# A change to a kernel

A Trainium2 kernel in Tile for eight cores. Each change is traced through the code before it is run; then its result is given, and at the end why.

## The inputs

From the reference program:

~~~python
kernel_name = 'mk_xattn_ffn_d1_seqx_r8_a8bc39'
~~~

The reference program's inputs, by name, type and shape, before any split over the cores:

~~~text
x: bfloat16 [8, 128, 256]
ctx_2048: bfloat16 [8, 128, 256]
L0_xattn_Wh: bfloat16 [2, 128, 128]
L0_xattn_wg_w: bfloat16 [256, 256]
L0_xattn_wo_w: bfloat16 [256, 256]
L0_xattn_gn_gamma: bfloat16 [256]
L0_xattn_gn_beta: bfloat16 [256]
L0_ffn_gate_w: bfloat16 [64, 256]
L0_ffn_w_gate_up: bfloat16 [64, 352, 256]
L0_ffn_w_down: bfloat16 [64, 256, 176]
L0_ffn_ws_gate_up: bfloat16 [704, 256]
L0_ffn_ws_down: bfloat16 [256, 352]
~~~

## The kernel

This version passes the check below.

~~~python
import numpy as np
import concourse.bass as bass
from concourse import mybir
BF = mybir.dt.bfloat16
F32 = mybir.dt.float32
ACTF = mybir.ActivationFunctionType
ALU = mybir.AluOpType
AX = mybir.AxisListType
CORES = ("core_a", "core_b", "hbm")
B, S, D, HD, H = 8, 128, 256, 128, 2
SL = 16
FF = 176
SLOTS = 32
CAP = SLOTS
def input_shard_spec():
    return {
        "x": (None, CORES, None),
    }
def _mask_table():
    gam = 1.0 - 2.0 ** (-5.0 - np.arange(H, dtype=np.float64))
    idx = np.arange(S, dtype=np.float64)
    expo = idx[None, :] - idx[:, None]
    d = np.where(expo[None] <= 0, gam[:, None, None] ** expo[None], 0.0)
    dn = d / np.sqrt(d.sum(-1))[:, None, :] / np.sqrt(float(HD))
    m = dn.transpose(2, 0, 1)
    m = m.reshape(S, H, 8, SL).transpose(2, 0, 1, 3).reshape(8 * S, 1, H * SL)
    return np.concatenate([m, -m], axis=1).astype(np.float32)
ET = mybir.EngineType
def kernel(tc, ins, outs):
    nc = tc.nc
    with tc.sbuf_pool(name="sb", bufs=1) as sb, tc.psum_pool(name="ps", bufs=7) as ps, \
            tc.psum_pool(name="psc", bufs=1) as psc:
        with tc.manual_schedule():
            _kernel(nc, tc, ins, outs, sb, ps, psc)
def _kernel(nc, tc, ins, outs, sb, ps, psc):
    out = outs[0]
    x_d, ctx_d = ins["x"], ins["ctx_2048"]
    wh_d, wg_d, wo_d = ins["L0_xattn_Wh"], ins["L0_xattn_wg_w"], ins["L0_xattn_wo_w"]
    gam_d, bet_d = ins["L0_xattn_gn_gamma"], ins["L0_xattn_gn_beta"]
    gate_d = ins["L0_ffn_gate_w"]
    wgu_d, wdn_d = ins["L0_ffn_w_gate_up"], ins["L0_ffn_w_down"]
    wsgu_d, wsdn_d = ins["L0_ffn_ws_gate_up"], ins["L0_ffn_ws_down"]
    mask_d = nc.inline_tensor(_mask_table(), name="decay_mask")
    V, A, P, SP = nc.vector, nc.scalar, nc.gpsimd, nc.sync
    mm = nc.tensor.matmul
    tp = nc.tensor.transpose
    def T(shape, dt, name):
        return sb.tile(shape, dt, name=name)
    def psf(name):
        return ps.tile([128, 512], F32, name=name, tag="bank")
    def psb(name):
        return ps.tile([128, 1024], BF, name=name, tag="bank")
    def pfb(name):
        return ps.tile([128, 1024], BF, name=name, tag="bank")
    def cp(eng, dst, src):
        (A.copy if eng == "A" else V.tensor_copy)(dst, src)
    xall = T([128, 8, D], BF, "xall")
    rall = T([128, 8, 8], BF, "rall")
    z = T([128, 4, 2, 2, D], BF, "z")
    fin = T([128, B, D], BF, "fin")
    xs = T([128, D], BF, "xs")
    kn = [T([128, 4, D], BF, f"kn{i}") for i in range(2)]
    wh = T([128, H, HD], BF, "wh")
    wg = T([128, 2, D], BF, "wg")
    wo = T([128, 2, D], BF, "wo")
    gat2 = T([128, D], BF, "gat2")
    maskt = T([128, 2, H * SL], F32, "maskt")
    na = T([128, 8, D], BF, "na")
    nb = T([128, 8, D], BF, "nb")
    ncc = T([128, 8, D], BF, "ncc")
    dn = [T([128, 4, 2, FF], BF, f"dn{i}") for i in range(2)]
    wsn = T([128, 2, 3, D], BF, "wsn")
    wsd = T([128, 2, 352], BF, "wsd")
    gb = T([128, 2, 2], BF, "gb")
    ident = T([128, 128], BF, "ident")
    ones = T([128, 128], BF, "ones")
    lt = T([128, 128], BF, "lt")
    iot = T([128, SLOTS, 16], BF, "iot")
    sidx = T([128, 2], mybir.dt.int32, "sidx")
    A.dma_start(out=wh[:], in_=wh_d[:, :, :].rearrange("h d e -> d h e"))
    SP.dma_start(out=xs[:], in_=x_d[:, :, :].rearrange("b s d -> (b s) d"))
    SP.dma_start(out=kn[0][:], in_=ctx_d[0:4].rearrange("b t d -> t b d"))
    SP.dma_start(out=kn[1][:], in_=ctx_d[4:8].rearrange("b t d -> t b d"))
    V.memset(ones[:], 1.0)
    zer = T([128, HD], BF, "zer")
    slot = T([128, 2], F32, "slot")
    vone = T([128, 1], BF, "vone")
    eps = T([128, 1], F32, "eps")
    dum = T([128, 1], F32, "dum")
    V.memset(vone[:], 1.0 / D)
    eps3 = T([128, 1], F32, "eps3")
    V.memset(eps[:], 1e-5)
    V.memset(eps3[:], 1e-3)
    V.memset(zer[:], 0.0)
    V.memset(ncc[32:64], 0.0)
    A.activation(dum[:], eps[:], ACTF.Abs_reciprocal_sqrt)
    P.affine_select(ident[:], ones[:], pattern=[[-1, 128]], compare_op=ALU.is_equal, fill=0.0, base=0, channel_multiplier=1)
    P.iota(sidx[:], pattern=[[0, 2]], base=0, channel_multiplier=1)
    P.iota(iot[:], pattern=[[1, SLOTS], [0, 16]], base=1, channel_multiplier=0, allow_small_or_imprecise_dtypes=True)
    P.affine_select(lt[:], ones[:], pattern=[[1, 128]], compare_op=ALU.is_gt, fill=0.0, base=0, channel_multiplier=-1)
    with nc.allow_non_contiguous_dma(reason="512 scalars"):
        P.dma_start(out=gb[:, 0], in_=gam_d[:].rearrange("(c p) -> p c", p=128))
        P.dma_start(out=gb[:, 1], in_=bet_d[:].rearrange("(c p) -> p c", p=128))
    P.dma_start(out=wo[:], in_=wo_d[:, :].rearrange("(c p) n -> p c n", p=128))
    P.dma_start(out=gat2[:], in_=gate_d[:, :].unsqueeze(0).to_broadcast([2, 64, D]))
    pid = nc.sync.partition_id()
    e0 = pid * 8
    SP.dma_start(out=na[:, 0:4], in_=wgu_d[bass.ds(e0, 4), 0:128, :].rearrange("e f h -> f e h"))
    SP.dma_start(out=wg[:], in_=wg_d[:, :].rearrange("(c p) n -> p c n", p=128))
    SP.dma_start(out=maskt[:], in_=mask_d[bass.ds(pid * 128, 128), :, :])
    SP.dma_start(out=na[:, 4:8], in_=wgu_d[bass.ds(e0 + 4, 4), 0:128, :].rearrange("e f h -> f e h"))
    for g in range(2):
        SP.dma_start(out=nb[:, 4 * g:4 * g + 4], in_=wgu_d[bass.ds(e0 + 4 * g, 4), FF:FF + 128, :].rearrange("e f h -> f e h"))
    SP.dma_start(out=ncc[0:48], in_=wgu_d[bass.ds(e0, 8), 128:FF, :].rearrange("e f h -> f e h"))
    SP.dma_start(out=ncc[64:112], in_=wgu_d[bass.ds(e0, 8), FF + 128:2 * FF, :].rearrange("e f h -> f e h"))
    for g in range(2):
        SP.dma_start(out=wsn[:, g, 0:2], in_=wsgu_d[352 * g:352 * g + 256, :].rearrange("(c p) h -> p c h", p=128))
    SP.dma_start(out=wsn[0:96, :, 2], in_=wsgu_d[:, :].rearrange("(g f) h -> f g h", g=2)[256:352])
    SP.dma_start(out=dn[0][:], in_=wdn_d[bass.ds(e0, 4)].rearrange("e (p t) f -> p e t f", t=2))
    a1s = [T([112, 512], BF, f"a1_{q}") for q in range(4)]
    cctx = tc.collective(replica_groups=[list(range(8))], shared_outs=[xall[:], rall[:], z[:], fin[:]], sems=11)
    cc = cctx.__enter__()
    pc = psc.tile([128, 512], F32, name="p_c")
    def warm(n):
        for _ in range(n):
            mm(pc[:, 0:128], ones[:], ones[:], start=True, stop=True)
    wgt = T([128, 8, 2, 384], BF, "wgt")
    wd0 = T([128, 8, D], BF, "wd0")
    wd1 = T([112, 8, D], BF, "wd1")
    wst = T([128, 2, 2, 352], BF, "wst")
    wsdt = T([128, 3, D], BF, "wsdt")
    def p_gu(src, n, lo, c, g):
        def go(eng):
            pp = pfb(f"p_gu{lo}_{c}{g}")
            for i in range(4):
                tp(pp[:, i * n:(i + 1) * n], src[0:n, 4 * g + i, c * 128:(c + 1) * 128], ident[0:n, 0:n])
            ev = lambda eng: cp(eng, wgt[:, 4 * g:4 * g + 4, c, lo:lo + n], pp[:, 0:4 * n].rearrange("p (e f) -> p e f", e=4))
            return ev(eng) if eng else ev
        return go
    def p_dn(q, k):
        def go(eng):
            pp = pfb(f"p_dn{q}{k}")
            lo, n, dst = (0, 128, wd0) if k == 0 else (64, 112, wd1)
            for i in range(4):
                tp(pp[0:n, i * 128:(i + 1) * 128], dn[q // 2][:, 2 * (q % 2) + i // 2, i % 2, lo:lo + n], ident[:])
            cp(eng, dst[:, 2 * q:2 * q + 2], pp[0:n, 0:512].rearrange("p (e f) -> p e f", e=2))
        return go
    CH = ((0, 128), (128, 128), (256, 96))
    def p_ws(c, g):
        def go(eng):
            pp = pfb(f"p_ws{c}{g}")
            for i, (lo, n) in enumerate(CH):
                tp(pp[:, lo:lo + n], wsn[0:n, g, i, c * 128:(c + 1) * 128], ident[0:n, 0:n])
            cp(eng, wst[:, c, g], pp[:, 0:352])
        return go
    def p_wsd(g):
        def go(eng):
            pp = pfb(f"p_wsd{g}")
            n = CH[2 * g][1]
            for i in range(4 - 2 * g):
                lo = CH[2 * g + i // 2][0]
                tp(pp[0:n, i * 128:(i + 1) * 128], wsd[:, i % 2, lo:lo + n], ident[:])
            w = 512 - 256 * g
            cp(eng, wsdt[0:n, 2 * g:2 * g + w // 256], pp[0:n, 0:w].rearrange("p (i f) -> p i f", f=256))
        return go
    prep = [p_gu(na, 128, 0, c, g) for g in range(2) for c in range(2)]
    prep += [p_gu(nb, 128, 128, c, g) for g in range(2) for c in range(2)]
    prep += [p_gu(ncc, 112, 256, c, 0) for c in range(2)]
    prep += [p_dn(0, k) for k in range(2)]
    prep += [p_gu(ncc, 112, 256, c, 1) for c in range(2)]
    prep += [p_ws(c, g) for g in range(2) for c in range(2)]
    prep += [p_dn(1, k) for k in range(2)]
    prep += [p_wsd(g) for g in range(2)]
    prep += [p_dn(q, k) for q in (2, 3) for k in range(2)]
    def fill_mm():
        return prep.pop(0)(None)
    def fill(engs):
        for e in engs:
            if prep:
                prep.pop(0)(e)
    def rstd(name, src, e):
        t = T([128, 1], F32, name)
        A.activation(t[:], src, ACTF.Abs_reciprocal_sqrt, bias=e[:], scale=1.0)
        return t
    def ksplit(q):
        pk = psb(f"p_kt{q}")
        for i in range(4):
            tp(pk[:, i * 128:(i + 1) * 128], kn[q // 2][:, 2 * (q % 2) + i // 2, (i % 2) * 128:(i % 2 + 1) * 128], ident[:])
        return pk
    kt = T([128, B, H, 128], BF, "kt")
    def kcopy(eng, q, pk):
        cp(eng, kt[:, 2 * q:2 * q + 2], pk[:, 0:512].rearrange("p (b h t) -> p b h t", b=2, h=2))
    warm(23)
    p0 = psb("p_wht")
    for h in range(H):
        tp(p0[:, h * 128:(h + 1) * 128], wh[:, h], ident[:])
    wht = T([128, H, HD], BF, "wht")
    st = T([128, 6], F32, "ln1_st")
    V.bn_stats(st[:], xs[:])
    mv = T([128, 2], F32, "ln1_mv")
    V.bn_aggr(mv[:], st[:])
    r = rstd("ln1_r", mv[:, 1:2], eps)
    A.copy(wht[:], p0[:, 0:256].rearrange("p (h e) -> p h e", h=2))
    xn = T([128, D], BF, "xn")
    V.tensor_scalar(xn[:], xs[:], mv[:, 0:1], r[:], op0=ALU.subtract, op1=ALU.mult)
    rs = T([128, H], F32, "rs")
    V.tensor_reduce(rs[:], wh[:], axis=AX.X, op=ALU.add)
    nrs = T([128, H], F32, "nrs")
    V.tensor_single_scalar(nrs[:], rs[:], -1.0 / D, op=ALU.mult)
    p2 = psb("p_xt")
    for h in range(H):
        tp(p2[:, h * 128:(h + 1) * 128], xn[:, h * 128:(h + 1) * 128], ident[:])
    p1 = psf("p_g")
    for h in range(H):
        mm(p1[:, h * 128:(h + 1) * 128], wht[:, h], wht[:, h], start=True, stop=True)
    pk0 = ksplit(0)
    xt = T([128, H, 128], BF, "xt")
    V.tensor_copy(xt[:], p2[:, 0:256].rearrange("p (h e) -> p h e", h=2))
    kcopy("V", 0, pk0)
    wc = T([128, H, D], BF, "wc")
    def wcen(eng, h, g):
        eng.tensor_scalar(wc[:, h, g * HD:(g + 1) * HD], wh[:, h] if g == h else zer[:], nrs[:, h:h + 1], None, op0=ALU.add)
    wcen(P, 0, 0)
    wcen(P, 0, 1)
    wcen(P, 1, 0)
    gbf = T([128, 2], F32, "gbf")
    P.tensor_copy(gbf[:], gb[:, 0])
    gm = T([128, H, HD], BF, "gm")
    A.copy(gm[:], p1[:, 0:256].rearrange("p (h e) -> p h e", h=2))
    pk1 = ksplit(1)
    p3 = psf("p_u")
    for h in range(H):
        mm(p3[:, h * 128:(h + 1) * 128], gm[:, h], xt[:, h], start=True, stop=True)
    pk2 = ksplit(2)
    kcopy("A", 1, pk1)
    pk3 = ksplit(3)
    u = T([128, H, 128], BF, "u")
    V.tensor_copy(u[:], p3[:, 0:256].rearrange("p (h e) -> p h e", h=2))
    kcopy("A", 2, pk2)
    kcopy("V", 3, pk3)
    fill("V")
    p4 = psf("p_s")
    mm(p4[:, 0:H * SL], ident[:], zer[:, 0:H * SL], start=True, stop=False)
    def scores(b0, b1):
        for b in range(b0, b1):
            for h in range(H):
                mm(p4[:, h * SL:(h + 1) * SL], kt[:, b, h], u[:, h, b * SL:(b + 1) * SL], start=False, stop=(b == B - 1 and h == H - 1))
    scores(0, 4)
    p7 = psf("p_w")
    for n in range(2):
        for c in range(2):
            mm(p7[:, n * 128:(n + 1) * 128], wg[:, c, n * 128:(n + 1) * 128], xt[:, c], start=(c == 0), stop=(c == 1))
    scores(4, 8)
    warm(4)
    am = T([128, 2, H * SL], F32, "am")
    V.tensor_tensor(am[:], p4[:, 0:H * SL].unsqueeze(1).to_broadcast([128, 2, H * SL]), maskt[:], op=ALU.mult)
    at = T([128, H * SL], BF, "at")
    V.scalar_tensor_tensor(at[:], am[:, 0], 1.0, am[:, 1], op0=ALU.max, op1=ALU.max)
    wog = T([128, 2, D], BF, "wog")
    for n in range(2):
        A.activation(wog[:, n], wo[:, n], ACTF.Copy, scale=gbf[:, n:n + 1])
    wr = T([128, 2, 128], BF, "wr")
    A.activation(wr[:], p7[:, 0:256].rearrange("p (n t) -> p n t", n=2), ACTF.Relu)
    wob = T([128, 2, D], BF, "wob")
    for n in range(2):
        P.tensor_scalar(wob[:, n], wo[:, n], gb[:, 1, n:n + 1], None, op0=ALU.mult)
    wcen(V, 1, 1)
    fill("V")
    gsum = T([128, 1], F32, "gsum")
    junk = T([128, D], BF, "junk")
    A.activation(junk[:], gat2[:], ACTF.Copy, accum_out=gsum[:])
    p5 = [psf(f"p_z{h}") for h in range(H)]
    for h in range(H):
        for b in range(B):
            mm(p5[h][:, b * SL:(b + 1) * SL], kn[b // 4][:, b % 4, h * 128:(h + 1) * 128], at[:, h * SL:(h + 1) * SL], start=True, stop=True)
    late = fill_mm()
    late2 = fill_mm()
    zt = T([128, H, 128], BF, "zt")
    A.copy(zt[:, 1], p5[1][:, 0:128])
    V.tensor_copy(zt[:, 0], p5[0][:, 0:128])
    gmean = T([128, 1], F32, "gmean")
    V.tensor_single_scalar(gmean[:], gsum[:], 1.0 / D, op=ALU.mult)
    gcen = T([128, D], F32, "gcen")
    V.tensor_scalar(gcen[:], gat2[:], gmean[:], None, op0=ALU.subtract)
    late("A")
    ghl = T([128, D], BF, "ghl")
    P.tensor_copy(ghl[:], gcen[:])
    P.tensor_tensor(ghl[64:128], gcen[64:128], ghl[64:128], op=ALU.subtract)
    p6 = [psf(f"p_o{i}") for i in range(2)]
    for i in range(2):
        for n in range(2):
            for h in range(H):
                mm(p6[i][:, n * 128:(n + 1) * 128], wc[:, h, n * 128:(n + 1) * 128], zt[:, h], start=(h == 0), stop=(h == 1))
    p6v = [p[:, 0:256].rearrange("p (n t) -> p n t", n=2) for p in p6]
    yt = T([128, 2, 128], BF, "yt")
    sq = T([128, 2, 128], BF, "sq")
    A.activation(sq[:], p6v[1], ACTF.Square)
    V.tensor_tensor(yt[:], p6v[0], wr[:], op=ALU.mult)
    late2("V")
    pr = psf("p_wb")
    for c in range(2):
        mm(pr[:, 0:D], wr[:, c], wob[:, c], start=(c == 0), stop=False)
    mm(pr[:, 0:D], ident[:], xs[:], start=False, stop=True)
    xr = T([128, D], F32, "xr")
    A.copy(xr[:], pr[:, 0:D])
    fill("V")
    pv = psf("p_var")
    for c in range(2):
        mm(pv[:, 0:1], sq[:, c], vone[:], start=(c == 0), stop=(c == 1))
    p8 = psf("p_wo")
    for c in range(2):
        mm(p8[:, 0:D], yt[:, c], wog[:, c], start=(c == 0), stop=(c == 1))
    ro = rstd("gn_r", pv[:, 0:1], eps3)
    pg = psb("p_gt")
    for c in range(2):
        tp(pg[:, c * 128:(c + 1) * 128], ghl[:, c * 128:(c + 1) * 128], ident[:])
    gt = T([128, 2, 2, 64], BF, "gt")
    A.copy(gt[:], pg[:, 0:256].rearrange("p (c k e) -> p c k e", c=2, k=2))
    fill("A")
    warm(2)
    x1 = T([128, D], BF, "x1")
    V.scalar_tensor_tensor(x1[:], p8[:, 0:D], ro[:], xr[:], op0=ALU.mult, op1=ALU.add)
    px = psb("p_x1t")
    for c in range(2):
        tp(px[:, c * 128:(c + 1) * 128], x1[:, c * 128:(c + 1) * 128], ident[:])
    x1t = T([128, 2, 128], BF, "x1t")
    A.copy(x1t[:], px[:, 0:256].rearrange("p (c t) -> p c t", c=2))
    late = fill_mm()
    st2 = T([128, 6], F32, "ln2_st")
    V.bn_stats(st2[:], x1[:])
    mv2 = T([128, 2], F32, "ln2_mv")
    V.bn_aggr(mv2[:], st2[:])
    r2 = rstd("ln2_r", mv2[:, 1:2], eps)
    A.activation(dum[:], r2[:], ACTF.Silu)
    late("V")
    x2 = T([128, D], BF, "x2")
    V.tensor_scalar(x2[:], x1[:], mv2[:, 0:1], r2[:], op0=ALU.subtract, op1=ALU.mult)
    inc = cc.remote_dma_broadcast_einops(xall[:], x2[:], remote_sem=cc.sems[0], repeat="R p f -> S p R f")
    cc.wait_inc(cc.sems[0], inc, acquire=[xall[:]])
    pl = psf("p_lg")
    for c in range(2):
        for k in range(2):
            mm(pl[:, 0:64], x1t[:, c], gt[:, c, k], start=(c == 0 and k == 0), stop=(c == 1 and k == 1))
    fill("A")
    lg = pl[:, 0:64]
    m8 = T([128, 8], F32, "m8")
    V.max(out=m8[:], in_=lg)
    msk = T([128, 64], BF, "msk")
    V.tensor_scalar(msk[:], lg, m8[:, 5:6], None, op0=ALU.is_ge)
    prk = psf("p_rk")
    mm(prk[:, 0:64], lt[:], msk[:], start=True, stop=True)
    mm(prk[:, 64:128], ones[:], msk[:], start=True, stop=True)
    most = T([128, 1], mybir.dt.int32, "most")
    eln = T([128, 64], F32, "eln")
    V.tensor_scalar(eln[:], lg, m8[:, 0:1], r2[:], op0=ALU.subtract, op1=ALU.mult)
    rw = T([128, 2, 64], BF, "rw")
    r1 = rw[:, 0]
    V.tensor_reduce(most[:], prk[:, 64:128], axis=AX.X, op=ALU.max)
    V.scalar_tensor_tensor(r1, prk[:, 0:64], 1.0, msk[:], op0=ALU.add, op1=ALU.mult)
    V.memset(dn[1][:, 0, 0, 0:1], 0.0)
    SP.dma_start(out=dn[1][:], in_=wdn_d[bass.ds(e0 + 4, 4)].rearrange("e (p t) f -> p e t f", t=2))
    SP.dma_start(out=wsd[:], in_=wsdn_d[:, :].rearrange("(p t) f -> p t f", t=2))
    inc = cc.remote_dma_broadcast_einops(rall[:], r1, remote_sem=cc.sems[1], rearrange="R p (S e) -> S p R e")
    cc.wait_inc(cc.sems[1], inc, acquire=[rall[:]])
    th = T([128, 64], F32, "th")
    A.activation(th[:], eln[:], ACTF.Tanh, scale=-0.5)
    tnum = T([128, 64], F32, "tnum")
    tden = T([128, 64], F32, "tden")
    P.tensor_scalar(tnum[:], th[:], -1.0, 1.0, op0=ALU.mult, op1=ALU.add)
    P.tensor_scalar(tden[:], th[:], 1.0, None, op0=ALU.add)
    for q in range(4):
        P.memset(a1s[q][:], 0.0)
    pz = psb("p_x2t")
    for c in range(2):
        tp(pz[:, c * 128:(c + 1) * 128], x2[:, c * 128:(c + 1) * 128], ident[:])
    x2t = T([128, 2, 128], BF, "x2t")
    V.tensor_copy(x2t[:], pz[:, 0:256].rearrange("p (c t) -> p c t", c=2))
    ex = T([128, 64], F32, "ex")
    esum = T([128, 1], F32, "esum")
    exm = T([128, 64], F32, "exm")
    s6 = T([128, 1], F32, "s6")
    den = T([128, 1], F32, "den")
    rden = T([128, 1], F32, "rden")
    def weights():
        V.reciprocal(tden[:], tden[:])
        V.scalar_tensor_tensor(ex[:], tnum[:], 1.0, tden[:], op0=ALU.mult, op1=ALU.mult, accum_out=esum[:])
        V.scalar_tensor_tensor(exm[:], ex[:], 1.0, msk[:], op0=ALU.mult, op1=ALU.mult, accum_out=s6[:])
        V.scalar_tensor_tensor(den[:], esum[:], 1e-20, s6[:], op0=ALU.mult, op1=ALU.add)
        V.reciprocal(rden[:], den[:])
        V.tensor_scalar(rw[:, 1], exm[:], rden[:], None, op0=ALU.mult)
    def overflow():
        wov = T([128, 64], F32, "ov_w")
        wov2 = T([128, 64], F32, "ov_w2")
        acc = T([128, D], F32, "ov_acc")
        gun = T([88, 4, D], BF, "ov_gun")
        gut = T([128, 2, 4, 88], BF, "ov_gut")
        dnn = T([128, 2, FF], BF, "ov_dnn")
        dnt = T([88, 2, D], BF, "ov_dnt")
        sil = T([88, 2, 128], BF, "ov_sil")
        act = T([88, 2, 128], BF, "ov_act")
        weights()
        V.tensor_scalar(wov2[:], r1, float(CAP), rden[:], op0=ALU.is_gt, op1=ALU.mult)
        V.tensor_tensor(wov[:], wov2[:], exm[:], op=ALU.mult)
        V.memset(acc[:], 0.0)
        with tc.For_i(0, 64, 1) as i:
            SP.dma_start(out=gun[:], in_=wgu_d[bass.ds(i, 1)].rearrange("o (c p) h -> p (o c) h", p=88))
            SP.dma_start(out=dnn[:], in_=wdn_d[bass.ds(i, 1)].rearrange("o (p t) f -> p (o t) f", t=2))
            pa = psb("ov_pa")
            for c in range(2):
                for k in range(4):
                    tp(pa[:, (c * 4 + k) * 88:(c * 4 + k + 1) * 88], gun[:, k, c * 128:(c + 1) * 128], ident[0:88, 0:88])
            V.tensor_copy(gut[:], pa[:, 0:704].rearrange("p (c k f) -> p c k f", c=2, k=4))
            pb = psb("ov_pb")
            for k in range(2):
                for t in range(2):
                    tp(pb[0:88, (k * 2 + t) * 128:(k * 2 + t + 1) * 128], dnn[:, t, k * 88:(k + 1) * 88], ident[:])
            V.tensor_copy(dnt[:], pb[0:88, 0:512].rearrange("p (k f) -> p k f", k=2))
            ph = psf("ov_ph")
            for k in range(4):
                for c in range(2):
                    mm(ph[0:88, k * 128:(k + 1) * 128], gut[:, c, k], x2t[:, c], start=(c == 0), stop=(c == 1))
            A.activation(sil[:], ph[0:88, 0:256].rearrange("p (k t) -> p k t", k=2), ACTF.Silu)
            V.tensor_tensor(act[:], ph[0:88, 256:512].rearrange("p (k t) -> p k t", k=2), sil[:], op=ALU.mult)
            py = psf("ov_py")
            for k in range(2):
                mm(py[:, 0:D], act[:, k], dnt[:, k], start=(k == 0), stop=(k == 1))
            V.scalar_tensor_tensor(acc[:], py[:, 0:D], wov[:, 0:1], acc[:], op0=ALU.mult, op1=ALU.add)
            V.tensor_copy(wov2[:, 0:63], wov[:, 1:64])
            V.tensor_copy(wov[:, 0:63], wov2[:, 0:63])
        V.tensor_tensor(x1[:].rearrange("p (k t) -> p t k", t=2), acc[:].rearrange("p (t k) -> p t k", t=2),
                        x1[:].rearrange("p (k t) -> p t k", t=2), op=ALU.add)
    fill("VA")
    count = nc.values_load(most[0:1, 0:1], min_val=0, max_val=128)
    with tc.If(count > CAP):
        overflow()
    fill("VAAA")
    pd = T([128, 4, SLOTS, 8, 2], BF, "pd")
    xd = T([128, 2, 4, 8, 2, 2, 16], BF, "xd")
    y = T([128, 4, 2, 2, D], BF, "y")
    acts = {}
    def onehot(q):
        V.tensor_tensor(pd[:, q], rall[:, :, 2 * q:2 * q + 2].unsqueeze(1).to_broadcast([128, SLOTS, 8, 2]),
                        iot[:].rearrange("p j (s e) -> p j s e", e=2), op=ALU.is_equal)
    def dispatch(q, engs):
        for c in range(2):
            pq = psf(f"p_xd{q}{c}")
            for s in range(8):
                mm(pq[:, s * 64:(s + 1) * 64], xall[:, s, c * 128:(c + 1) * 128], pd[:, q, :, s].rearrange("p j e -> p e j"), start=True, stop=True)
            cp(engs[c], xd[:, c, q].rearrange("p s e h j -> p (s e h j)"), pq[:, 0:512])
    def dispatch4(q):
        for c in range(2):
            for g in range(2):
                pq = psf(f"p_xd{q}{c}{g}")
                for s in range(4):
                    mm(pq[:, s * 64:(s + 1) * 64], xall[:, 4 * g + s, c * 128:(c + 1) * 128], pd[:, q, :, 4 * g + s].rearrange("p j e -> p e j"), start=True, stop=True)
                cp("VA"[g], xd[:, c, q, 4 * g:4 * g + 4].rearrange("p s e h j -> p (s e h j)"), pq[:, 0:256])
    def gateup(q):
        tl, g0, u0 = psf(f"p_tl{q}"), psf(f"p_g0{q}"), psf(f"p_u0{q}")
        for dst, lo, n in ((tl, 256, 112), (g0, 0, 128), (u0, 128, 128)):
            for k in range(2):
                for c in range(2):
                    mm(dst[0:n, k * 256:(k + 1) * 256], wgt[:, 2 * q + k, c, lo:lo + n],
                       xd[:, c, q, :, k].rearrange("p s h j -> p h s j"), start=(c == 0), stop=(c == 1))
        s0 = T([128, 512], BF, f"s0_{q}")
        s1 = T([48, 512], BF, f"s1_{q}")
        a0 = T([128, 512], BF, f"a0_{q}")
        a1 = a1s[q]
        A.activation(s1[:], tl[0:48, :], ACTF.Silu)
        A.activation(s0[:], g0[:], ACTF.Silu)
        V.tensor_tensor(a1[64:112, :], tl[64:112, :], s1[:], op=ALU.mult)
        V.tensor_tensor(a0[:], u0[:], s0[:], op=ALU.mult)
        acts[q] = (a0, a1)
    def send(q, k0, k1, sem):
        inc = cc.remote_dma_broadcast_einops(z[:, q, k0:k1].rearrange("p k h d -> p (k h d)"), y[:, q, k0:k1].rearrange("p k h d -> p (k h d)"),
                                             remote_sem=sem, rearrange="R (S p) f -> S (R p) f")
        cc.wait_inc(sem, inc, acquire=[z[:, q, k0:k1]])
    def down(q, last=False):
        a0, a1 = acts[q]
        for k in range(2):
            e = 2 * q + k
            py = [psf(f"p_y{e}{i}") for i in range(2 if last else 1)]
            for hf in range(2):
                cols = slice(k * 256 + hf * 128, k * 256 + (hf + 1) * 128)
                o = py[1][:, 0:256] if last and hf else py[0][:, hf * 256:(hf + 1) * 256]
                mm(o, a0[:, cols], wd0[:, e], start=True, stop=False)
                mm(o, a1[:, cols], wd1[:, e], start=False, stop=True)
            if last:
                A.copy(y[:, q, k, 0], py[0][:, 0:256])
                V.tensor_copy(y[:, q, k, 1], py[1][:, 0:256])
                send(q, k, k + 1, cc.sems[2 + q + k])
            else:
                cp("V" if k == 0 else "A", y[:, q, k], py[0][:].rearrange("p (h d) -> p h d", h=2))
        if not last:
            send(q, 0, 2, cc.sems[2 + q])
    pwt = T([128, 8, 2, 128], BF, "pwt")
    def combine(q, last):
        for k in range(2):
            for hf in range(2):
                mm(pc[:, 0:D], pwt[:, 2 * q + k, hf], z[:, q, k, hf], start=False, stop=(last and k == 1 and hf == 1))
    ssil = T([128, 3, 128], BF, "ssil")
    sact = T([128, 3, 128], BF, "sact")
    def shared():
        sg, su = psf("p_sg"), psf("p_su")
        for g, dst in enumerate((sg, su)):
            for i, (lo, n) in enumerate(CH):
                for c in range(2):
                    mm(dst[0:n, i * 128:(i + 1) * 128], wst[:, c, g, lo:lo + n], x2t[:, c], start=(c == 0), stop=(c == 1))
        for n, i0, i1 in ((128, 0, 2), (96, 2, 3)):
            A.activation(ssil[0:n, i0:i1], sg[0:n, i0 * 128:i1 * 128].rearrange("p (i t) -> p i t", t=128), ACTF.Silu)
        for n, i0, i1 in ((128, 0, 2), (96, 2, 3)):
            V.tensor_tensor(sact[0:n, i0:i1], su[0:n, i0 * 128:i1 * 128].rearrange("p (i t) -> p i t", t=128), ssil[0:n, i0:i1], op=ALU.mult)
    r1t = T([128, 8, 128], BF, "r1t")
    wtt = T([128, 8, 128], BF, "wtt")
    po = T([128, 2, 8, 128], BF, "po")
    rwt = T([128, 128], BF, "rwt")
    rwd = tc.dram_tile([2, 8, 8, 128], BF, name="rwd")
    def slots():
        pp = psb("p_rwt")
        tp(pp[:, 0:128], rw[:].rearrange("p k c -> p (k c)"), ident[:])
        V.tensor_copy(rwt[:], pp[:, 0:128])
        SP.dma_start(out=rwd[:].rearrange("k r e t -> (k r e) t"), in_=rwt[:])
        for k, dst in enumerate((r1t, wtt)):
            SP.dma_start(out=dst[:].rearrange("p e t -> p (e t)"),
                         in_=rwd[k].rearrange("r e t -> r (e t)").unsqueeze(1).to_broadcast([8, 16, 1024]))
    onehot(0)
    fill("VV")
    dispatch4(0)
    fill("AA")
    onehot(1)
    onehot(2)
    onehot(3)
    weights()
    gateup(0)
    dispatch(1, "AA")
    fill("VA")
    slots()
    V.tensor_single_scalar(sidx[:], sidx[:], 15, op=ALU.bitwise_and)
    V.tensor_single_scalar(slot[:, 0:1], sidx[:, 0:1], 1.0, op=ALU.add)
    V.tensor_single_scalar(slot[:, 1:2], sidx[:, 1:2], 17.0, op=ALU.add)
    gateup(1)
    dispatch(2, "AA")
    fill("A")
    shared()
    down(0)
    fill("VA")
    gateup(2)
    dispatch(3, "AA")
    for hf in range(2):
        V.tensor_scalar(po[:, hf], r1t[:], slot[:, hf:hf + 1], None, op0=ALU.is_equal)
    for hf in range(2):
        P.tensor_tensor(pwt[:, :, hf], po[:, hf], wtt[:], op=ALU.mult)
    down(1)
    fill("AVV")
    gateup(3)
    down(2)
    for i, (lo, n) in enumerate(CH):
        mm(pc[:, 0:D], sact[0:n, i], wsdt[0:n, i], start=(i == 0), stop=False)
    down(3, True)
    assert not prep
    for q in range(4):
        combine(q, q == 3)
    fo = T([128, D], BF, "fo")
    V.tensor_tensor(fo[:].rearrange("p (k t) -> p t k", t=2), pc[:, 0:D].rearrange("p (t k) -> p t k", t=2),
                    x1[:].rearrange("p (k t) -> p t k", t=2), op=ALU.add)
    for h in range(4):
        inc = cc.remote_dma_broadcast_einops(fin[:, 2 * h:2 * h + 2], fo[32 * h:32 * h + 32], remote_sem=cc.sems[7 + h],
                                             repeat="R (b s) f -> S (R s) b f", sizes={"s": SL})
        cc.wait_inc(cc.sems[7 + h], inc, acquire=[fin[:, 2 * h:2 * h + 2]])
    cctx.__exit__(None, None, None)
    for h in range(4):
        SP.dma_start(out=out[2 * h:2 * h + 2].rearrange("b p d -> p b d"), in_=fin[:, 2 * h:2 * h + 2])
~~~

## The check

Each version is built for the chip and then run in the instruction-level simulator with its race detector on. The run must end, and the outputs must be finite and agree with the reference within bounds. A version can fail by a data race, a semaphore race, a deadlock, NaN or inf, wrong values, a read of memory that it has not written, or a refusal by the build. The simulator fills memory that was never written with NaN and refuses most reads of bytes that still belong to an earlier tile. Tile gives a tile its slot at its first write; tiles of one tag take their slots in the order in which the code first writes them, while other ready work may be reordered; a deadlock over slots is found when the kernel is built.

## Change 1, to the kernel above

~~~diff
--- before.py
+++ after.py
@@ -143,7 +143,8 @@
             lo, n, dst = (0, 128, wd0) if k == 0 else (64, 112, wd1)
             for i in range(4):
                 tp(pp[0:n, i * 128:(i + 1) * 128], dn[q // 2][:, 2 * (q % 2) + i // 2, i % 2, lo:lo + n], ident[:])
-            cp(eng, dst[:, 2 * q:2 * q + 2], pp[0:n, 0:512].rearrange("p (e f) -> p e f", e=2))
+            ev = lambda eng: cp(eng, dst[:, 2 * q:2 * q + 2], pp[0:n, 0:512].rearrange("p (e f) -> p e f", e=2))
+            return ev(eng) if eng else ev
         return go
     CH = ((0, 128), (128, 128), (256, 96))
     def p_ws(c, g):
@@ -151,7 +152,8 @@
             pp = pfb(f"p_ws{c}{g}")
             for i, (lo, n) in enumerate(CH):
                 tp(pp[:, lo:lo + n], wsn[0:n, g, i, c * 128:(c + 1) * 128], ident[0:n, 0:n])
-            cp(eng, wst[:, c, g], pp[:, 0:352])
+            ev = lambda eng: cp(eng, wst[:, c, g], pp[:, 0:352])
+            return ev(eng) if eng else ev
         return go
     def p_wsd(g):
         def go(eng):
@@ -161,7 +163,8 @@
                 lo = CH[2 * g + i // 2][0]
                 tp(pp[0:n, i * 128:(i + 1) * 128], wsd[:, i % 2, lo:lo + n], ident[:])
             w = 512 - 256 * g
-            cp(eng, wsdt[0:n, 2 * g:2 * g + w // 256], pp[0:n, 0:w].rearrange("p (i f) -> p i f", f=256))
+            ev = lambda eng: cp(eng, wsdt[0:n, 2 * g:2 * g + w // 256], pp[0:n, 0:w].rearrange("p (i f) -> p i f", f=256))
+            return ev(eng) if eng else ev
         return go
     prep = [p_gu(na, 128, 0, c, g) for g in range(2) for c in range(2)]
     prep += [p_gu(nb, 128, 128, c, g) for g in range(2) for c in range(2)]
@@ -410,30 +413,29 @@
                 for k in range(4):
                     tp(pa[:, (c * 4 + k) * 88:(c * 4 + k + 1) * 88], gun[:, k, c * 128:(c + 1) * 128], ident[0:88, 0:88])
             V.tensor_copy(gut[:], pa[:, 0:704].rearrange("p (c k f) -> p c k f", c=2, k=4))
-            pb = psb("ov_pb")
             for k in range(2):
                 for t in range(2):
-                    tp(pb[0:88, (k * 2 + t) * 128:(k * 2 + t + 1) * 128], dnn[:, t, k * 88:(k + 1) * 88], ident[:])
-            V.tensor_copy(dnt[:], pb[0:88, 0:512].rearrange("p (k f) -> p k f", k=2))
-            ph = psf("ov_ph")
+                    tp(pa[0:88, (k * 2 + t) * 128:(k * 2 + t + 1) * 128], dnn[:, t, k * 88:(k + 1) * 88], ident[:])
+            V.tensor_copy(dnt[:], pa[0:88, 0:512].rearrange("p (k f) -> p k f", k=2))
             for k in range(4):
                 for c in range(2):
-                    mm(ph[0:88, k * 128:(k + 1) * 128], gut[:, c, k], x2t[:, c], start=(c == 0), stop=(c == 1))
-            A.activation(sil[:], ph[0:88, 0:256].rearrange("p (k t) -> p k t", k=2), ACTF.Silu)
-            V.tensor_tensor(act[:], ph[0:88, 256:512].rearrange("p (k t) -> p k t", k=2), sil[:], op=ALU.mult)
-            py = psf("ov_py")
+                    mm(pc[0:88, k * 128:(k + 1) * 128], gut[:, c, k], x2t[:, c], start=(c == 0), stop=(c == 1))
+            A.activation(sil[:], pc[0:88, 0:256].rearrange("p (k t) -> p k t", k=2), ACTF.Silu)
+            V.tensor_tensor(act[:], pc[0:88, 256:512].rearrange("p (k t) -> p k t", k=2), sil[:], op=ALU.mult)
             for k in range(2):
-                mm(py[:, 0:D], act[:, k], dnt[:, k], start=(k == 0), stop=(k == 1))
-            V.scalar_tensor_tensor(acc[:], py[:, 0:D], wov[:, 0:1], acc[:], op0=ALU.mult, op1=ALU.add)
+                mm(pc[:, 0:D], act[:, k], dnt[:, k], start=(k == 0), stop=(k == 1))
+            V.scalar_tensor_tensor(acc[:], pc[:, 0:D], wov[:, 0:1], acc[:], op0=ALU.mult, op1=ALU.add)
             V.tensor_copy(wov2[:, 0:63], wov[:, 1:64])
             V.tensor_copy(wov[:, 0:63], wov2[:, 0:63])
         V.tensor_tensor(x1[:].rearrange("p (k t) -> p t k", t=2), acc[:].rearrange("p (t k) -> p t k", t=2),
                         x1[:].rearrange("p (k t) -> p t k", t=2), op=ALU.add)
     fill("VA")
+    held = [fill_mm() for _ in range(4)]
     count = nc.values_load(most[0:1, 0:1], min_val=0, max_val=128)
     with tc.If(count > CAP):
         overflow()
-    fill("VAAA")
+    held[0]("V")
+    held[1]("A")
     pd = T([128, 4, SLOTS, 8, 2], BF, "pd")
     xd = T([128, 2, 4, 8, 2, 2, 16], BF, "xd")
     y = T([128, 4, 2, 2, D], BF, "y")
@@ -523,16 +525,17 @@
             SP.dma_start(out=dst[:].rearrange("p e t -> p (e t)"),
                          in_=rwd[k].rearrange("r e t -> r (e t)").unsqueeze(1).to_broadcast([8, 16, 1024]))
     onehot(0)
-    fill("VV")
+    held[2]("V")
+    held[3]("A")
     dispatch4(0)
-    fill("AA")
+    fill("AVA")
     onehot(1)
     onehot(2)
     onehot(3)
     weights()
     gateup(0)
     dispatch(1, "AA")
-    fill("VA")
+    fill("VAA")
     slots()
     V.tensor_single_scalar(sidx[:], sidx[:], 15, op=ALU.bitwise_and)
     V.tensor_single_scalar(slot[:, 0:1], sidx[:, 0:1], 1.0, op=ALU.add)
~~~

### Trace

**Step 1. Hunks in order.**
- `p_dn`, `p_ws`, `p_wsd`: the closing copy becomes `ev`, run at once if `eng` is given, returned otherwise. Touches tag "bank" tiles, `wd0`, `wd1`, `wst`, `wsdt`.
- `overflow`: `pb` goes and its transposes land in `pa`; `ph` and `py` go and their matmuls land in `pc`, the single tile of pool `psc`.
- Before the `If`: `held = [fill_mm() for _ in range(4)]` writes four banks. After it: `held[0]("V")`, `held[1]("A")` in place of `fill("VAAA")`.
- After `onehot(0)`: `held[2]("V")`, `held[3]("A")` in place of `fill("VV")`. Then `fill("AA")` becomes `fill("AVA")` and `fill("VA")` becomes `fill("VAA")`.

**Step 2. Do the closures bind the right names?** `ev = lambda eng: cp(eng, dst[:, 2 * q:2 * q + 2], pp[0:n, 0:512]...)` reads `dst`, `pp`, `n` from one call of `go`, and `q` from one call of `p_dn`. Each call has its own frame, so `held[0]` and `held[1]` keep k=0 (n=128, `wd0`) and k=1 (n=112, `wd1`). In `p_ws` the loop rebinds only `i`, `lo`, `n`, which its `ev` does not use. In `p_wsd`, `n` and `w` are fixed before `ev`, and the loop changes only `i` and `lo`. Calling with "V" still copies at once because `ev(eng)` runs. The binding holds.

**Step 3. Prep count.** The list is 4 (na) + 4 (nb) + 2 (ncc g0) + 2 (dn0) + 2 (ncc g1) + 4 (ws) + 2 (dn1) + 2 (wsd) + 4 (dn2, dn3) = 26. Pops before the change region: `fill("V")` twice, `late`, `late2`, `fill("V")`, `fill("A")`, second `late`, `fill("A")`: 8 items. `fill("VA")` takes 9 and 10, the ncc g0 pair. `held` takes 11 to 14: `p_dn(0,0)`, `p_dn(0,1)`, ncc g1 c0 and c1. "AVA" takes 15 to 17, "VAA" 18 to 20, then "A" 21, "VA" 22 and 23, "AVV" 24 to 26. `assert not prep` is met. Before the change, items 11 to 14, 15 and 16, 17 and 18, 19 and 20 summed to the same 20.

**Step 4. Is every weight written before its reader?**
- `gateup(0)` and `gateup(1)` read experts 0 to 3 of `wgt`: items 1 to 10 less the g1 ones, all issued.
- `gateup(2)` needs ncc g1, items 13 and 14, now evacuated by `held[2]` and `held[3]`.
- `shared()` needs `wst`, items 15 to 18, finished by "VAA".
- `down(0)` needs items 11 and 12, evacuated by `held[0]` and `held[1]`.
- `down(1)` needs 19 and 20; `wsdt` is items 21 and 22; `down(2)` and `down(3)` need 23 to 26.

Every reader stands after its copy in program order, so the tile dependencies attach to the intended writer. No stale or unwritten read here.

**Step 5. Are the sources of the held transposes ready?** Items 11 and 12 read `dn[0]`, loaded near the start by `SP.dma_start(out=dn[0][:], ...)`. Items 13 and 14 read `ncc[0:112]`: rows 0 to 47 and 64 to 111 come from DMA, and rows 48 to 63 from `V.memset(ncc[32:64], 0.0)`. Nothing rewrites them. The later overwrite is of `dn[1]`, which these items do not touch.

**Step 6. Can the seven banks run out?** Suspicion: four banks stay open across the `If` with a loop inside. Before `held`, the tiles `p_lg`, `p_rk`, `p_x2t` and the two of `fill("VA")` all have their last reader already printed: `eln`, `th` by way of `eln`, `most`, `r1`, `x2t`, and the two copies. So each can be released with no later instruction needed. The held four take four slots, leaving three. Inside the loop only `pa` asks for one; `pb`, `ph` and `py` would have made four, which exceeds three, and that is why they moved. After the `If`, all four held copies precede `dispatch4(0)` in the code. That call asks for 4 banks with its copies inside it; "AVA" then asks for 3. No request waits for a copy that stands behind it. The copies on V stand behind `onehot(0)`, which waits for `rall`; that broadcast was sent before, on every core, so the wait does not depend on a held bank. A slot cycle is not formed.

**Step 7. `pa` reused in one trip.** Trip i=0: 8 transposes fill columns 0 to 703, `V.tensor_copy(gut[:], pa[:, 0:704]...)` reads them, then 4 transposes write `pa[0:88, 0:512]` and V copies those. The second write of the same tile is a write after a read, which Tile tracks per access, so PE gets a wait on the first copy. Shapes: an 88-row output from a `dnn[:, t, k*88:...]` 128x88 input with a 128-wide identity, as before, in BF. 88 and 128 columns are even, so 2-byte pairs stay aligned. Trip 1 and trip 63 repeat this after the back edge, a full barrier by default.

**Step 8. `pc` reused in one trip.** Gate and up groups fill `pc[0:88, 0:512]`, each k closing both c before the next `start`. The PSUM page of the Trainium skill says a first matmul clears the bits of the bank but not the data, so finished groups keep their sums. A then reads columns 0 to 255, V reads 256 to 511 with `sil`, and both reads precede the `py` matmuls, which need `act`. The overwrite of `pc[:, 0:D]` with `start` clears all four quadrants and overwrites. V then reads 128 partitions, all written. The next trip's write follows that read across the barrier. No engine pair meets in the bank unordered, since Tile serializes same-bank pairs inside a tensor.

**Step 9. Does `pc` carry anything across the branch?** Before it only `warm` wrote `pc`, and nobody reads that. `warm(2)` is the last warm call, ahead of the branch. Afterwards the accumulation opens with `mm(pc[:, 0:D], sact[0:n, i], wsdt[0:n, i], start=(i == 0), stop=False)`, where i=0 covers 128 partitions and 256 columns. The `combine` matmuls with `start=False` therefore add onto that sum whether or not the branch ran. No open group is destroyed.

**Step 10. Operands and engines.** New accesses are PE writes to PSUM, and A or V reads of it; none lands on P. `V.tensor_tensor(act[:], pc..., sil[:])` has one PSUM input. `pc` is F32, fitting matmul outputs, and its 512 columns are one bank. Collective semaphores and sends are untouched. No SBUF tile is added.

**Step 11. Weighing.** The riskiest new access is the four banks held across the `If`; it closes on the single `pa` request inside, and on `held[3]("A")` standing before `dispatch4(0)`. The remaining doubt is how the builder treats slots kept live over a branch, which the printed lines do not show in detail. The forecast is a pass.

Verdict before the run: it passes the check (chance of passing: 88 in 100).

### Result

The version passed the check.

## Why change 1 passed

A near version deadlocked:

~~~text
concourse.bass_interp.DeadlockException: Deadlock detected!
Tile ov_pa_563 (needed by I-530, BassTileConditionalBlock from kernel.py::438) is waiting for a slot of tag 'bank' of pool 'ps' (bufs=7); only 4 of that tag's slots are held (by p_dn00_496, p_dn01_501, p_gu256_01_506, p_gu256_11_511), but this control-flow block can't start until as many are free as its body uses.
If the tiles on a line above must be live at the same time, raise bufs= for their tag or give some of them another tag.
Core 0, ins I-597, InstTensorCopy from kernel.py::56 deadlocked waiting for instruction I-530, BassTileConditionalBlock from kernel.py::438 to start in instruction I-597
[cut]
~~~

From that version to this one:

~~~diff
--- before.py
+++ after.py
@@ -414,19 +414,16 @@
                     tp(pa[:, (c * 4 + k) * 88:(c * 4 + k + 1) * 88], gun[:, k, c * 128:(c + 1) * 128], ident[0:88, 0:88])
             V.tensor_copy(gut[:], pa[:, 0:704].rearrange("p (c k f) -> p c k f", c=2, k=4))
-            pb = psb("ov_pb")
             for k in range(2):
                 for t in range(2):
-                    tp(pb[0:88, (k * 2 + t) * 128:(k * 2 + t + 1) * 128], dnn[:, t, k * 88:(k + 1) * 88], ident[:])
-            V.tensor_copy(dnt[:], pb[0:88, 0:512].rearrange("p (k f) -> p k f", k=2))
-            ph = psf("ov_ph")
+                    tp(pa[0:88, (k * 2 + t) * 128:(k * 2 + t + 1) * 128], dnn[:, t, k * 88:(k + 1) * 88], ident[:])
+            V.tensor_copy(dnt[:], pa[0:88, 0:512].rearrange("p (k f) -> p k f", k=2))
             for k in range(4):
                 for c in range(2):
-                    mm(ph[0:88, k * 128:(k + 1) * 128], gut[:, c, k], x2t[:, c], start=(c == 0), stop=(c == 1))
-            A.activation(sil[:], ph[0:88, 0:256].rearrange("p (k t) -> p k t", k=2), ACTF.Silu)
-            V.tensor_tensor(act[:], ph[0:88, 256:512].rearrange("p (k t) -> p k t", k=2), sil[:], op=ALU.mult)
-            py = psf("ov_py")
+                    mm(pc[0:88, k * 128:(k + 1) * 128], gut[:, c, k], x2t[:, c], start=(c == 0), stop=(c == 1))
+            A.activation(sil[:], pc[0:88, 0:256].rearrange("p (k t) -> p k t", k=2), ACTF.Silu)
+            V.tensor_tensor(act[:], pc[0:88, 256:512].rearrange("p (k t) -> p k t", k=2), sil[:], op=ALU.mult)
             for k in range(2):
-                mm(py[:, 0:D], act[:, k], dnt[:, k], start=(k == 0), stop=(k == 1))
-            V.scalar_tensor_tensor(acc[:], py[:, 0:D], wov[:, 0:1], acc[:], op0=ALU.mult, op1=ALU.add)
+                mm(pc[:, 0:D], act[:, k], dnt[:, k], start=(k == 0), stop=(k == 1))
+            V.scalar_tensor_tensor(acc[:], pc[:, 0:D], wov[:, 0:1], acc[:], op0=ALU.mult, op1=ALU.add)
             V.tensor_copy(wov2[:, 0:63], wov[:, 1:64])
             V.tensor_copy(wov[:, 0:63], wov2[:, 0:63])
~~~

The risk is in bank slots. `held = [fill_mm() for _ in range(4)]` leaves four tiles of tag "bank" written but not copied out when the `If` is reached, and their copies, `held[0]("V")` to `held[3]("A")`, stand after it. Of `bufs=7`, three slots remain.

The rule comes from the message: a control-flow block "can't start until as many are free as its body uses". The near version's body names four tiles of the tag, `ov_pa`, `ov_pb`, `ov_ph` and `ov_py`. It reports four slots held, by `p_dn00_496`, `p_dn01_501`, `p_gu256_01_506` and `p_gu256_11_511`, the four held tiles. Three free against four needed: the block cannot start, and an `InstTensorCopy` waits for the block, likely one of the held copies.

In this version `pb` becomes `pa`, and `ph` and `py` become `pc`, which lies in pool `psc`. The body asks for one slot, `pa = psb("ov_pa")`, and three are free.

The sharing stays sound. `gut` is copied from `pa` before the second transposes, `sil` and `act` are read from `pc` before the down matmuls that need `act`, and the final sum reopens `pc` with `start=(i == 0)` after the branch.

On a chip. No chip run of this version is shown, and a pass in the simulator leaves that open.

The trace in hindsight. The forecast was right. Step 6 decided it: four held, three free, one asked inside the body, against four in the older body. The near version's message names the same four holders and the same count. Recounted: 26 prep items, 8 popped before `fill("VA")`, held items 11 to 14, and 20 by the end of "VAA"; all agree. Steps 8 and 9 on `pc` agree with the code: each group closes before the next start, and the last sum opens with a start over 128 partitions and 256 columns. One sentence of step 6 is false: it says that the copies on V stand behind `onehot(0)`, but `held[0]("V")` stands right after the `If`, ahead of `onehot(0)`, and only `held[2]("V")` stands behind it; the conclusion of the step is not changed. The doubt left in step 11, slots kept live over a branch, is settled: here the block needs its body's slots of tag "bank" free before it starts, and three suffice for one.

To carry over: when PSUM tiles that the block's body does not use are left open across a Tile `If`, count the tag's slots less all tiles that hold one against the new slots that the block's body asks for, since the block starts only when as many are free; then check that any tile reused to save slots is read out before its next write.
